# A change to a kernel

A Trainium2 kernel in raw Bass. Each change is traced through the code before it is run; then its result is given, and at the end why.

## The inputs

From the reference program:

~~~python
kernel_name = 'mk_cond_resid_d2_seqx_r4_dc1de0'
~~~

The reference program's inputs, by name, type and shape:

~~~text
x: float32 [16, 256, 256]
cond_64: float32 [16, 64]
mask_BxS_bf1: bool [16, 256]
L0_cond_g_norm: float32 [256]
L0_cond_Wq: float32 [256, 1024]
L0_cond_Wkv: float32 [256, 128]
L0_cond_q_scale: float32 [64]
L0_cond_k_scale: float32 [64]
L0_cond_null_attn_bias: float32 [16]
L0_cond_w0: float32 [1, 256]
L0_cond_b0: float32 [256]
L0_cond_g0: float32 [256]
L0_cond_w1: float32 [256, 256]
L0_cond_b1: float32 [256]
L0_cond_g1: float32 [256]
L0_cond_w2: float32 [256, 16]
L0_cond_b2: float32 [16]
L0_cond_Wout: float32 [1024, 256]
L0_cond_g_out: float32 [256]
L1_cond_wt: float32 [8, 256]
L1_cond_wg: float32 [8, 64]
L1_cond_w_gate: float32 [8, 256, 128]
L1_cond_w_up: float32 [8, 256, 128]
L1_cond_w_down: float32 [8, 128, 256]
L1_cond_sw_gate: float32 [256, 256]
L1_cond_sw_up: float32 [256, 256]
L1_cond_sw_down: float32 [256, 256]
~~~

## The kernel

This version passes the check below. Parts that the changes do not touch are left out, as marked.

~~~python
from contextlib import ExitStack
import numpy as np
import concourse.bass as bass
from concourse import mybir
ALU = mybir.AluOpType
ACT = mybir.ActivationFunctionType
AX = mybir.AxisListType.X
F32 = mybir.dt.float32
BF16 = mybir.dt.bfloat16
F32R = mybir.dt.float32r
U8 = mybir.dt.uint8
U32 = mybir.dt.uint32
I32 = mybir.dt.int32
P = 128
B, N, D = 16, 256, 256
HEADS, DH = 16, 64
PAIRS = HEADS // 2
KC = D // P
E, SHARED = 8, 2
BLOCKS = E + SHARED
COND = 64
NULL_ROWS = 64
TOK = 512
# ... lines 24 to 27 left out
STEPS = 4
ALL = GROUPS * STEPS
GH = 2 * STEPS
KVN = 2 * DH + HEADS
LN_EPS = 1e-5
# ... lines 33 to 35 left out
WB_RING = 2
FIRST_WEIGHTS = (1, 2, 0)
H_RING = 3
W_RING = 3
POOL_TILES = 1
TURN_LAG = 3
# ... lines 42 to 47 stand in the diff
WEIGH_AT = {2: 2, 3: 3, 4: 4, 6: 5, 8: 6, 10: 7, 12: 8, 14: 9}
FIRST, SECOND, WHOLE = range(0, 2), range(2, 4), range(0, 4)
# ... lines 50 to 53 left out
    te.matmul(dst, a_hi, b_hi, start=start, stop=False)
    te.matmul(dst, a_lo, b_hi, start=False, stop=False)
    return te.matmul(dst, a_hi, b_lo, start=False, stop=stop)
class Events:
    def __init__(self, sem, per, base=0):
        self.sem, self.per, self.base = sem, per, base
    def at(self, r, c):
        return r * self.per + (c + self.base)
def need(eng, ev, r, c):
    value = ev.at(r, c)
    if isinstance(value, int) and value <= ev.base:
        return
    eng.wait_ge(ev.sem, value)
def stand(eng, waited):
    eng.sem_inc(waited, 1)
class Chain:
# ... lines 70 to 73 left out
    def link(self, eng, ins):
        self.c += 1
        assert self.c <= self.ev.per
        ins.then_inc(self.ev.sem, 1)
        eng.wait_ge(self.ev.sem, self.ev.at(self.r, self.c))
    def end(self):
        assert self.c == self.ev.per, (self.c, self.ev.per)
def attention_moe(nc, x, condT, condR, mask, wq, wkv, wout, wgu, wdown, wt, wgT, gnorm,
                  rows, smalls, w1, w2, out):
# ... lines 83 to 89 stand in the diff
        def sb(name, shape, dt=F32):
            return ctx.enter_context(nc.sbuf_tensor(name, shape, dt))
        def ps(name, shape):
            return ctx.enter_context(nc.psum_tensor(name, shape, F32))
        def events(name, per, base=0):
            return Events(ctx.enter_context(nc.semaphore(name)), per, base)
        PARTS = ("hi", "lo")
        Wall = [sb(f"Wall_{part}", [P, KC, KVN + HEADS * DH], F32R) for part in PARTS]
        KV0, Q0 = 0, KVN
        WtP = sb("WtP", [P, KC, 2 * E], F32R)
        I2 = sb("I2", [2 * E, E])[:]
        Wout = [sb(f"Wout_{part}", [P, PAIRS, D], F32R) for part in PARTS]
        Wd = sb("Wd", [P, BLOCKS, D])
        Wt = sb("Wt", [P, KC, E])
        bias = sb("bias", [P, HEADS, N])
        null_bias = sb("null_bias", [P, HEADS])
        Unull = sb("Unull", [P, D])
        cond_logits = sb("cond_logits", [P, B, E])
        gout = sb("gout", [P, D])
        qk_scale = sb("qk_scale", [P, DH])
        ident = sb("ident", [P, P])
# ... lines 111 to 113 left out
        xin = sb("xin", [P, TILES, D])
        xres = sb("xres", [P, TILES, D])
        xnT = [sb(f"xnT_{part}", [P, KC, TOK], F32R) for part in PARTS]
# ... lines 117 to 121 left out
        T_SIZE = 2 * GH * (N + 1 + P + 1)
        work = sb("work", [P, T_SIZE])
# ... lines 124 to 157 left out
        Wb = sb("Wb", [P, WB_RING, TOK])
        LT = sb("LT", [2 * E, TOK])[:]
# ... lines 160 to 177 left out
        rows_b = flatb[:, 0:5 * D].rearrange("p (n d) -> p n d", n=5)
        w1s = flatb[:, 1280:1792].rearrange("p (c d) -> p c d", c=KC)
        ph = flatb[:, 1792:2304].rearrange("p (t d) -> p t d", t=2)
        pe = flatb[:, 2304:2816].rearrange("p (t d) -> p t d", t=2)
        phT = flatb[:, 2816:3328].rearrange("p (c n) -> p c n", c=KC)
        smalls_b = flatb[:, 3328:3584]
        w2s = flatb[:, 3584:3616].rearrange("p (c h) -> p c h", c=KC)
        misc = flatH[:, 0:512]
        vn_flat = flatH[:, 512:512 + PAIRS * NULL_ROWS]
        vn_cols = vn_flat.rearrange("p (q m) -> p q m", q=PAIRS)
        relbuf = flatH[0:HEADS, 1024:1024 + 2 * N]
        vnull = misc[:, 0:1]
        gn = misc[:, 1:3]
        pos = misc[:, 3:5]
        pst = misc[:, 8:20].rearrange("p (t s) -> p t s", t=2)
        pmv = misc[:, 20:24].rearrange("p (t s) -> p t s", t=2)
        pve = misc[:, 24:26]
        prs = misc[:, 26:28]
        nss = misc[:, 28:29]
        nrs = misc[:, 29:30]
        knull = misc[:, 32:96]
        relb = misc[:, 96:128].rearrange("p (t h) -> p t h", t=2)
        wnull = misc[:, 128:160]
        ones64 = misc[0:COND, 160:288]
        condx = misc[0:COND, 288:416].rearrange("p (b e) -> p b e", b=B)
        condTs = misc[0:COND, 416:432]
        wgTs = misc[0:COND, 432:440]
        knsq = misc[:, 440:441]
        posi = sb("posi", [P, 2], I32)
# ... lines 207 to 213 stand in the diff
        psT = ps("psT", [P, 2, 512])
        psO = ps("psO", [P, 512])
        psG = ps("psG", [P, 512])
        psY = ps("psY", [P, 2, 512])
        wo_banks = [psS[:, 0, 0:D], psS[:, 1, 0:D], psG[:, 0:D], psO[:, 0:D]]
        banks4 = [psT[:, 0, :], psT[:, 1, :], psS[:, 0, :], psS[:, 1, :]]
        def gate_bank(k, alone):
            return psT[:, k % 2, :] if alone else psG[:]
        def up_bank(k, alone):
            return psS[:, k % 2, :] if alone else psG[:]
        def value_bank(n):
            return psG if n >= LAST_VALUES and n % 2 == 0 else psO
# ... lines 226 to 231 stand in the diff
        ld_small = events("ld_small", 0)
        pre_v = events("pre_v", 0)
        pre_p = events("pre_p", 0)
        pre_t = events("pre_t", 0)
# ... lines 236 to 243 stand in the diff
        parts_out = [events(f"parts_out{i}", 0) for i in range(W_RING)]
        xin_in = events("xin_in", 16)
# ... lines 246 to 253 left out
        xnT_v = events("xnT_v", 3)
# ... lines 255 to 297 left out
        xnT_ps = events("xnT_ps", 2)
# ... lines 299 to 312 left out
        u_ps = events("u_ps", BLOCKS, W_RING)
        h_used = events("h_used", BLOCKS - 1)
# ... lines 315 to 323 stand in the diff
            need(eng, qs_done, r, t + 1)
            q3 = qs[t].rearrange("p (h d) -> p h d", h=HEADS)
            eng.tensor_tensor(q3, q3, rq[:, t, :].unsqueeze(2).to_broadcast([P, HEADS, DH]), ALU.mult) \
                .then_inc(done.sem, 1)
        @block.sync
        def _(sp):
            sp.sem_inc(wscr_in.sem, wscr_in.base)
# ... lines 331 to 347 stand in the diff
                sp.dma_start(xin[:], x_t[r]).then_inc(xin_in.sem, 16)
            def load_round(r):
                need(sp, mk_done, r - 1, 1)
                stand(sp, waited_sp)
                for i in range(2):
                    for a, b in ((0, N), (N, P)):
                        sp.dma_start(mask8[i * DH:i * DH + 1, :, a:a + b],
                                     mask[:, bass.ds(r * TOK, TOK)].rearrange("a (b j) -> a b j", b=BB)[:, :, 0:b]) \
# ... lines 356 to 358 left out
                sp.dma_start(xres[:], x_t[r]).then_inc(xres_in.sem, 16)
# ... lines 360 to 364 left out
            def experts(m):
# ... lines 366 to 373 left out
                for e in range(E):
# ... lines 375 to 377 left out
                    sp.dma_start(Wb[:, e % WB_RING, :], wscr.ap()[e:e + 1, :].to_broadcast([P, TOK])) \
                        .then_inc(wb_in[e % WB_RING].sem, 16)
                    if 1 <= e <= BLOCKS - 2 * W_RING:
                        load_weights(m, 2 * W_RING + e - 1)
            def store(m):
# ... lines 383 to 404 stand in the diff
                        sp.wait_ge(parts_done.sem, e - H_RING + 1)
                    sp.dma_start(H[:, e % H_RING, :], wgu[e].rearrange("p w c m -> p (w c m)")) \
# ... lines 407 to 431 left out
        def _(pool):
            pool.sem_inc(hw_done.sem, hw_done.base)
            pool.memset(ident[:], 0.0).then_inc(pre_p.sem, 1)
            pool.memset(neghalf[:], -0.5).then_inc(pre_p.sem, 1)
            pool.iota(posi[:], pattern=[[-P, 2]], base=N - 1, channel_multiplier=-1).then_inc(pre_p.sem, 1)
            pool.iota(iota8i[:], pattern=[[1, E]], base=0, channel_multiplier=0).then_inc(pre_p.sem, 1)
            pool.wait_ge(pre_p.sem, 4)
# ... lines 439 to 450 stand in the diff
                need(pool, ln_var, r, 1)
                pool.tensor_tensor(rstd[:], ve[:], neghalf[:, 0:TILES], ALU.pow).then_inc(rstd_done.sem, 1)
            def attention(r, moe, following):
# ... lines 454 to 460 left out
                for n in range(ALL):
# ... lines 462 to 470 left out
                    pool.tensor_tensor(T0[sl][:, hs, :], T0[sl][:, hs, :], rden[sl][:, 0, hs].unsqueeze(2)
                                       .to_broadcast([P, 2, P + 1]), ALU.mult).then_inc(norm_done.sem, 1)
# ... lines 473 to 476 left out
            def weigh(m, k):
                e = ORDER[k]
                need(pool, h_done, m, k + 1)
# ... lines 480 to 486 stand in the diff
            attention(ROUNDS - 1, ROUNDS - 2, None)
            for k in range(SHARED, BLOCKS):
# ... lines 489 to 513 stand in the diff
                                   psT[:, n, :].rearrange("p (t c) -> p t c", t=2)[:, :, 0:KVN], ACT.Copy) \
                        .then_inc(kvs_done.sem, 1)
            def attention(r, moe, following):
                if moe is not None:
                    route(moe)
                for t in range(TILES):
                    if t == 2 and moe is not None:
                        take_gate(moe, 0)
                    src = (psT if t % 2 == 0 else psS)[:, :, :].rearrange("p a c -> p (a c)")
# ... lines 523 to 528 stand in the diff
                        need(act, out_in, moe, 0)
                    act.activation(qs[t], src, ACT.Copy).then_inc(qs_done.sem, 1)
                    if t == 1:
# ... lines 532 to 534 left out
                        act.activation(KB[0][:, :, :], psO[:, :].rearrange("p (b j) -> p b j", b=BB),
                                       ACT.Copy).then_inc(kb_a.sem, 1)
# ... lines 537 to 542 left out
                for n in range(ALL + VALUE_LAG):
# ... lines 544 to 553 left out
                    if moe is None and 0 <= n - 2 < BLOCKS:
# ... lines 555 to 558 left out
                        act.activation(Wgu[:, e % W_RING, 0], H[:, e % H_RING, :].rearrange(
                            "p (w c m) -> p w c m", w=2, c=KC), ACT.Copy).then_inc(lead_done.sem, 1)
# ... lines 561 to 564 left out
            def turned_q(r, n):
                t, half = n // 2, n % 2
                need(act, qT_ps, r, n + 1)
                act.activation(qT[0][:, 4 * half:4 * half + 4, t * P:(t + 1) * P],
                               q_bank(n).rearrange("p (q i) -> p q i", q=4), ACT.Copy).then_inc(qT_a.sem, 1)
            def head_out(r, n):
                g, s = n // STEPS, n % STEPS
                need(act, pv_ps, r, n + 1)
                act.activation(qT[0][:, STEPS * (g % 2) + s, (g // 2) * N:(g // 2 + 1) * N], value_bank(n)[:, 0:N],
                               ACT.Copy).then_inc(o_lead.sem, 1)
            def exps(r, g, s):
# ... lines 576 to 578 left out
                for h in (2 * s, 2 * s + 1):
                    act.activation(T1[sl][:, h, :], T1[sl][:, h, :], ACT.Exp, scale=-1.0,
                                   bias=low[sl][:, 1, h:h + 1], accum_out=den[sl][:, 1, h:h + 1])
                need(act, s0_read, r, n + 1)
                for h in (2 * s, 2 * s + 1):
                    last = act.activation(T0[sl][:, h, :], T0[sl][:, h, :], ACT.Exp, scale=-1.0,
                                          bias=low[sl][:, 0, h:h + 1], accum_out=den[sl][:, 0, h:h + 1])
                last.then_inc(exp_done.sem, 1)
            def turned(r, n):
                need(act, pt1_ps, r, n + 1)
                need(act, pv_ps, r, n - 1)
                act.activation(PT[n % 2][:, :, P:3 * P], psT[:, 0, :].rearrange("p (h c) -> p h c", h=2),
                               ACT.Copy).then_inc(pt1_done.sem, 1)
            def route(m):
                for c, bank in ((0, psG), (1, psO)):
                    need(act, x1T_ps, m, c + 1)
                    act.activation(x1T[0][:, c, :], bank[:], ACT.Copy).then_inc(x1T_a.sem, 1)
            def logits(m):
                need(act, lt_ps, m, 1)
                need(act, wscr_in, m - 1, 16)
                act.activation(LT, psO[0:2 * E, :], ACT.Copy).then_inc(lt_done.sem, 1)
            def softmax(m):
                need(act, lg_done, m, 1)
                act.activation(lex[:], lgc[:], ACT.Exp, scale=0.5).then_inc(lex_done.sem, 1)
            def weights(m):
                need(act, wT_ps, m, 1)
                act.activation(WT, psO[0:E, :], ACT.Copy).then_inc(wT_done.sem, 1)
            def take_gate(m, k, alone=False):
                need(act, g_ps, m, k + 1)
# ... lines 608 to 614 stand in the diff
            attention(ROUNDS - 1, ROUNDS - 2, None)
# ... lines 616 to 624 left out
        def _(dve):
# ... lines 626 to 628 left out
            def pre(ins):
                count[0] += 1
                ins.then_inc(pre_v.sem, 1)
                dve.wait_ge(pre_v.sem, count[0])
                return count[0]
# ... lines 634 to 637 left out
            dve.wait_ge(pre_p.sem, 5)
            pre(dve.tensor_copy(pos, posi[:]))
            pre(dve.tensor_copy(iota8[:], iota8i[:]))
            def norm_stats(r):
                ch = vchain["ln1"]
                ch.start(r)
                need(dve, xin_in, r, 16)
                for t in range(TILES):
                    ins = dve.bn_stats(stats[:, t, :], xin[:, t, :])
                ch.link(dve, ins)
                stand(dve, waited)
                for t in range(TILES):
                    ins = dve.bn_aggr(mv[:, t, :], stats[:, t, :])
                ch.link(dve, ins)
                ch.end()
                dve.tensor_scalar(ve[:], mv[:, :, 1], LN_EPS, None, ALU.add).then_inc(ln_var.sem, 1)
            def norm_x(r):
                need(dve, rstd_done, r, 1)
                for t in range(TILES):
                    dve.tensor_scalar(xin[:, t, :], xin[:, t, :], mv[:, t, 0:1], rstd[:, t:t + 1],
# ... lines 658 to 667 stand in the diff
                        pre(dve.tensor_copy(
                            vn_flat[i * DH:(i + 1) * DH,
                                    first:first + (STEPS - 1) * (NULL_ROWS + 2) + 1:NULL_ROWS + 2],
                            vnull[i * DH:(i + 1) * DH, 0:1].to_broadcast([DH, STEPS])))
# ... lines 672 to 681 stand in the diff
            def null_columns():
                dve.wait_ge(w_scaled.sem, 2 * KC)
                for c in range(KC):
                    pre(dve.tensor_tensor(wprod, Wq_in[:, c, :].rearrange("p (h d) -> p h d", h=HEADS),
                                          knull.unsqueeze(1).to_broadcast([P, HEADS, DH]), ALU.mult))
                    pre(dve.tensor_reduce(wnull[:, c * HEADS:(c + 1) * HEADS], wprod, AX, ALU.add))
                pre(dve.tensor_copy(Wkvn_in[:, :, 2 * DH:], wnull.rearrange("p (c h) -> p c h", c=KC)))
            def kv_parts():
# ... lines 690 to 755 stand in the diff
                                      ALU.subtract).then_inc(xnT_v.sem, 1)
            def attention(r, moe, following):
# ... lines 758 to 760 left out
                ch.link(dve, dve.tensor_tensor(ksq[:], kvs[:, :, 0:DH], kvs[:, :, 0:DH], ALU.mult))
                ch.link(dve, dve.tensor_reduce(kss[:], ksq[:], AX, ALU.add))
# ... lines 763 to 769 stand in the diff
                ch.end()
                for i in range(2):
                    ins = dve.tensor_tensor(kd[:, :, i, :], kn[:], qk_scale[:].unsqueeze(1)
                                            .to_broadcast([P, TILES, DH]), ALU.mult)
                ins.then_inc(kd_done.sem, 1)
                need(dve, mask_in, r, 64)
                dve.tensor_scalar(MK[:], mask8[:], -BIG, BIG, ALU.mult, ALU.add).then_inc(mk_done.sem, 1)
# ... lines 777 to 782 stand in the diff
                                  KB[0][:, :, :].bitcast(F32), ALU.subtract).then_inc(kb_v.sem, 1)
                if moe is not None:
# ... lines 785 to 790 stand in the diff
                scale_q(dve, r, 1, qn_done)
# ... lines 792 to 801 left out
                if moe is not None:
                    leak(moe, 2)
# ... lines 804 to 811 stand in the diff
                        scores(r, n // STEPS, n % STEPS)
# ... lines 813 to 822 left out
                    if moe is None and 0 <= n - 3 < BLOCKS:
                        e = n - 3
                        dve.wait_ge(lead_done.sem, e + 1)
                        dve.tensor_tensor(Wgu[:, e % W_RING, 1], H[:, e % H_RING, :].rearrange(
                            "p (w c m) -> p w c m", w=2, c=KC), Wgu[:, e % W_RING, 0].bitcast(F32),
                            ALU.subtract).then_inc(parts_done.sem, 1)
# ... lines 829 to 850 left out
                for t, y in enumerate(wo_banks):
# ... lines 852 to 862 left out
                    dve.scalar_tensor_tensor(x1[:, t, :], x1[:, t, :], rstd2[:, t:t + 1], xres[:, t, :],
                                             ALU.mult, ALU.add).then_inc(x1_done.sem, 1)
# ... lines 865 to 926 left out
            def router_logits(m):
# ... lines 928 to 930 left out
                for i in range(BB):
                    ins = dve.tensor_tensor(
# ... lines 933 to 936 left out
            def router_shift(m):
                dve.tensor_tensor(lgc[:], lg[:], lgx[:].unsqueeze(2).to_broadcast([P, TILES, E]),
                                  ALU.subtract).then_inc(lg_done.sem, 1)
# ... lines 940 to 970 left out
            def x1_parts(m):
                for c, bank in ((0, psG), (1, psO)):
                    need(dve, x1T_a, m, c + 1)
                    dve.tensor_tensor(x1T[1][:, c, :], bank[:], x1T[0][:, c, :].bitcast(F32),
                                      ALU.subtract).then_inc(x1T_v.sem, 1)
            def leak(m, k):
                need(dve, gate_out, m, k + 1)
                dve.scalar_tensor_tensor(leaky[k % 2][:], leaky[k % 2][:], LEAKY, leaky[k % 2][:],
                                         ALU.mult, ALU.max).then_inc(leaky_done.sem, 1)
            def hidden(m, k, alone=False):
# ... lines 981 to 984 left out
                dve.tensor_tensor(H[:, k % H_RING, :], up_bank(k, alone), leaky[k % 2][:], ALU.mult) \
                    .then_inc(h_done.sem, 1)
            def sums(m, t):
# ... lines 988 to 994 stand in the diff
            attention(ROUNDS - 1, ROUNDS - 2, None)
# ... lines 996 to 1009 left out
        @block.tensor
# ... lines 1011 to 1044 stand in the diff
                    for t in range(TILES):
                        mm = te.transpose(psT[:, c, t * P:(t + 1) * P], xin[:, t, c * P:(c + 1) * P], ident[:])
                    mm.then_inc(xnT_ps.sem, 1)
            def keys(r):
                need(te, xnT_a, r, 1)
                need(te, xnT_v, r, 3)
                for t in range(TILES):
                    for c in range(KC):
                        mm = products(te, psT[:, t // 2, (t % 2) * 2 * P:(t % 2 + 1) * 2 * P],
                                      [part[:, c, t * P:(t + 1) * P] for part in xnT],
                                      [part[:, c, KV0:KV0 + 2 * P] for part in Wall], c == 0, c == KC - 1)
                    if t % 2 == 1:
                        mm.then_inc(kv_ps.sem, 1)
            def q_half(t, half):
                bank = psT if t % 2 == 0 else psS
                for c in range(KC):
                    mm = products(te, bank[:, half, :], [part[:, c, t * P:(t + 1) * P] for part in xnT],
# ... lines 1062 to 1068 left out
            def turn_q(r, n):
                t, half = n // 2, n % 2
# ... lines 1071 to 1078 left out
                for q in range(4):
                    mm = te.transpose(q_bank(n)[:, q * P:(q + 1) * P],
                                      qs[t][:, (4 * half + q) * P:(4 * half + q + 1) * P], ident[:])
                mm.then_inc(qT_ps.sem, 1)
            def attention(r, moe, following):
                need(te, x1_done, r - 1, TILES)
                if moe is not None:
# ... lines 1086 to 1093 stand in the diff
                    turn_logits(moe)
                need(te, kd_done, r, 1)
                for tt in range(TILES):
                    mm = te.transpose(psO[:, tt * P:(tt + 1) * P],
                                      kd[:, tt, :, :].rearrange("p a d -> p (a d)"), ident[:])
                mm.then_inc(kdT_ps.sem, 1)
                q_half(2, 1).then_inc(q_ps.sem, 1)
                if moe is not None:
# ... lines 1102 to 1108 stand in the diff
                    gate(moe, 1)
                for n in range(4):
# ... lines 1111 to 1216 left out
            def turn_x1(m):
                need(te, x1_done, m, TILES)
                need(te, ysum, m - 1, TILES)
                for c, bank in ((0, psG), (1, psO)):
                    for t in range(TILES):
                        mm = te.transpose(bank[:, t * P:(t + 1) * P], x1[:, t, c * P:(c + 1) * P], ident[:])
                    mm.then_inc(x1T_ps.sem, 1)
            def logits(m):
# ... lines 1225 to 1230 left out
                mm.then_inc(lt_ps.sem, 1)
            def turn_logits(m):
                need(te, lt_done, m, 1)
                need(te, ysum, m - 1, TILES)
                for t in range(TILES):
                    mm = te.matmul(psY[:, 0, t * E:(t + 1) * E], LT[:, t * P:(t + 1) * P], I2, start=(t == 0), stop=True,
                                   skip_group_check=True)
                mm.then_inc(lg_ps.sem, 1)
            def turn_weights(m):
                te.wait_ge(vchain["router"].ev.sem, vchain["router"].ev.at(m, vchain["router"].ev.per))
                for t in range(TILES):
                    mm = te.transpose(psO[0:E, t * P:(t + 1) * P], oh2[:, t, :], ident[:])
                mm.then_inc(wT_ps.sem, 1)
            def gate_up(m, k, w, bank):
                for c in range(KC):
                    mm = products(te, bank, [Wgu[:, k % W_RING, part, w, c, :] for part in range(2)],
# ... lines 1247 to 1261 left out
            def down(m, k, tiles):
# ... lines 1263 to 1268 left out
                for t in tiles:
                    mm = te.matmul(psY[:, t // 2, (t % 2) * D:(t % 2 + 1) * D],
                                   H[:, k % H_RING, t * P:(t + 1) * P], Wd[:, ORDER[k], :],
                                   start=(k == 0 and t % 2 == 0), stop=(k == BLOCKS - 1), skip_group_check=True)
                    if k == BLOCKS - 1:
# ... lines 1274 to 1285 stand in the diff
            attention(ROUNDS - 1, ROUNDS - 2, None)
            m = ROUNDS - 1
# ... lines 1288 to 1341 left out
~~~

## The check

Each version is built for the chip and then run in the instruction-level simulator with its race detector on. The run must end, and the outputs must be finite and agree with the reference within bounds. A version can fail by a data race, a semaphore race, a deadlock, NaN or inf, wrong values, a read of memory that it has not written, or a refusal by the build. The simulator fills memory that was never written with NaN and refuses most reads of bytes that still belong to an earlier tile.

## Change 1, to the kernel above

~~~diff
--- before.py
+++ after.py
@@ -42,6 +42,7 @@
 VALUE_LAG = 5
 NORM_AT = 8
 LAST_VALUES = 12
+BIAS_PARTS = 4
 UNITS_AT = {0: (4, 5), 2: (6, 7)}
 GATE_AT = {0: 3, 2: 4, 4: 5, 6: 6, 9: 7, 11: 8, 13: 9}
 UP_AT = {1: 3, 3: 4, 5: 5, 7: 6, 10: 7, 12: 8, 14: 9}
@@ -83,7 +84,7 @@
     wscr = nc.dram_tensor("wscr", (E, TOK), F32, kind="Internal")
     wexp = nc.dram_tensor("wexp", (BLOCKS, P, 2, 2, KC, P), F32, kind="Internal")
     bscr = nc.dram_tensor("bscr", (HEADS, 2 * N), F32, kind="Internal")
-    bscr2 = nc.dram_tensor("bscr2", (P, HEADS, N), F32, kind="Internal")
+    bscr2 = nc.dram_tensor("bscr2", (BIAS_PARTS, P, HEADS // BIAS_PARTS, N), F32, kind="Internal")
     x_t = x.rearrange("(r t p) d -> r p t d", t=TILES, p=P)
     out_t = out.rearrange("(r t p) d -> r p t d", t=TILES, p=P)
     with ExitStack() as ctx:
@@ -207,7 +208,8 @@
         iota8i = sb("iota8i", [P, E], I32)
         ksq0 = kn[:, 0, :]
         Wq_in = work[:, 0:KC * HEADS * DH].rearrange("p (c k) -> p c k", c=KC)
-        Wout_in = work[:, 2048:4096].rearrange("p (q d) -> p q d", q=PAIRS)
+        Wout_in = [half.rearrange("p (q d) -> p q d", q=PAIRS // 2) for half in
+                   (Wb[:, :, :].rearrange("p b t -> p (b t)"), work[:, T_SIZE - 4 * D:T_SIZE])]
         wprod = x1[:, :, :].rearrange("p t d -> p (t d)").rearrange("p (h d) -> p h d", h=HEADS)
         Wkvn_in = work[:, 4096:4096 + KC * KVN].rearrange("p (c k) -> p c k", c=KC)
         psS = ps("psS", [P, 2, 512])
@@ -226,6 +228,8 @@
         def q_bank(n):
             return banks4[n if n < 4 else n % 2]
         ld_rows = events("ld_rows", 0)
+        ld_null = events("ld_null", 0)
+        ld_kv = events("ld_kv", 0)
         ld_q = events("ld_q", 0)
         ld_out = events("ld_out", 0)
         ld_down = events("ld_down", 0)
@@ -236,8 +240,10 @@
         pre_a = events("pre_a", 0)
         w_scaled = events("w_scaled", 0)
         w_lead = events("w_lead", 0)
-        w_trail = events("w_trail", 0)
-        pre_d = events("pre_d", 0)
+        u_copied = events("u_copied", 0)
+        rel_out = events("rel_out", 0)
+        skewed = [events(f"skewed{i}", 0) for i in range(BIAS_PARTS)]
+        bias_in = [events(f"bias_in{i}", 0) for i in range(BIAS_PARTS)]
         wraw_in = [events(f"wraw_in{i}", 0) for i in range(H_RING)]
         lead_done = events("lead_done", 0)
         parts_done = events("parts_done", 0)
@@ -315,9 +321,9 @@
         down_ps = events("down_ps", TILES)
         waited = ctx.enter_context(nc.semaphore("waited"))
         waited_sp = ctx.enter_context(nc.semaphore("waited_sp"))
-        PRE_SMALL = 16 * 11
-        V_VAR0, V_CX, V_NSS, V_SILU0, V_ACT0, V_HT0 = 19, 26, 29, 32, 36, 37
-        V_VAR1, V_SILU1, V_ACT1, V_HT1, V_REL, V_RB, V_ALL = 48, 51, 54, 59, 64, 65, 65
+        PRE_SMALL = 16 * 8
+        V_MASK, V_VAR0, V_NSS, V_SILU0, V_ACT0, V_CX, V_KV, V_WALL = 2, 19, 22, 27, 29, 34, 43, 45
+        V_VAR1, V_SILU1, V_ACT1, V_REL, V_RB, V_WOUT = 51, 54, 55, 57, 58, 60
         block = ctx.enter_context(nc.Block())
         def scale_q(eng, r, t, done):
             need(eng, rq_done, r, t + 1)
@@ -331,17 +337,17 @@
             sp.sem_inc(out_in.sem, out_in.base)
             sp.dma_start(rows_b, rows[0:5, :].rearrange("n d -> (n d)").rearrange("(a m) -> a m", a=1)
                          .to_broadcast([P, 5 * D])).then_inc(ld_rows.sem, 16)
-            sp.dma_start(gout[:], rows[5:6, :].to_broadcast([P, D])).then_inc(ld_small.sem, 16)
-            sp.dma_start(smalls_b[:, 0:224], smalls.to_broadcast([P, 224])).then_inc(ld_small.sem, 16)
+            sp.dma_start(smalls_b[:, 0:224], smalls.to_broadcast([P, 224])).then_inc(ld_null.sem, 16)
+            sp.dma_start(gn, gnorm).then_inc(ld_kv.sem, 16)
+            sp.dma_start(Wkvn_in[:, :, 0:2 * DH], wkv).then_inc(ld_kv.sem, 16)
             sp.dma_start(w1s, w1).then_inc(ld_small.sem, 16)
-            sp.dma_start(w2s, w2).then_inc(ld_small.sem, 16)
             sp.dma_start(vnull[0:DH, :], condR[1:2, :].rearrange("a d -> d a")).then_inc(ld_small.sem, 16)
             sp.dma_start(vnull[DH:P, :], condR[1:2, :].rearrange("a d -> d a")).then_inc(ld_small.sem, 16)
-            sp.dma_start(gn, gnorm).then_inc(ld_small.sem, 16)
             sp.dma_start(condTs, condT).then_inc(ld_small.sem, 16)
             sp.dma_start(wgTs, wgT).then_inc(ld_small.sem, 16)
             sp.dma_start(Wt[:], wt).then_inc(ld_small.sem, 16)
-            sp.dma_start(Wkvn_in[:, :, 0:2 * DH], wkv).then_inc(ld_small.sem, 16)
+            sp.dma_start(w2s, w2).then_inc(ld_small.sem, 16)
+            sp.dma_start(gout[:], rows[5:6, :].to_broadcast([P, D])).then_inc(ld_small.sem, 16)
             def load_norm_x(r):
                 need(sp, xnT_ps, r - 1, 2)
                 stand(sp, waited_sp)
@@ -383,22 +389,23 @@
                 need(sp, ysum, m, TILES)
                 stand(sp, waited_sp)
                 sp.dma_start(out_t[m], yo).then_inc(out_in.sem, 16)
-            sp.dma_start(Wq_in, wq).then_inc(ld_q.sem, 16)
-            load_norm_x(0)
-            sp.wait_ge(pre_v.sem, 2)
+            sp.wait_ge(pre_v.sem, V_MASK)
             load_round(0)
-            sp.dma_start(Wout_in, wout).then_inc(ld_out.sem, 16)
             sp.dma_start(Wd[:], wdown).then_inc(ld_down.sem, 16)
             sp.wait_ge(pre_v.sem, V_RB)
-            sp.dma_start(bscr.ap(), relbuf).then_inc(pre_d.sem, 16)
-            sp.wait_ge(pre_d.sem, 16)
-            sp.dma_start(bscr2.ap().rearrange("p h j -> h p j"),
-                         bass.AP(tensor=bscr, offset=P - 1, ap=[[2 * N, HEADS], [-1, P], [1, N]])) \
-                .then_inc(pre_d.sem, 16)
-            sp.wait_ge(pre_d.sem, 32)
-            sp.dma_start(bias[:], bscr2.ap()).then_inc(pre_d.sem, 16)
+            sp.dma_start(bscr.ap(), relbuf).then_inc(rel_out.sem, 16)
+            sp.wait_ge(rel_out.sem, 16)
+            n = HEADS // BIAS_PARTS
+            for i in range(BIAS_PARTS + 1):
+                if i < BIAS_PARTS:
+                    sp.dma_start(bscr2.ap()[i].rearrange("p h j -> h p j"),
+                                 bass.AP(tensor=bscr, offset=P - 1 + n * i * 2 * N, ap=[[2 * N, n], [-1, P], [1, N]])) \
+                        .then_inc(skewed[i].sem, 16)
+                if i > 0:
+                    sp.wait_ge(skewed[i - 1].sem, 16)
+                    sp.dma_start(bias[:, n * (i - 1):n * i, :], bscr2.ap()[i - 1]).then_inc(bias_in[i - 1].sem, 16)
             load_norm_x(1)
-            sp.wait_ge(pre_v.sem, V_ALL)
+            sp.wait_ge(pre_v.sem, V_WOUT)
             for e in range(BLOCKS + 2):
                 if e < BLOCKS:
                     if e >= H_RING:
@@ -439,12 +446,7 @@
             pool.affine_select(out=ident[:], in_=ident[:], compare_op=ALU.not_equal, fill=1.0, base=0,
                                pattern=[[-1, P]], channel_multiplier=1).then_inc(pre_p.sem, 1)
             pool.wait_ge(pre_p.sem, 5)
-            for k, out_, in_ in ((V_VAR0, prs, pve), (V_NSS, nrs, nss), (V_VAR1, prs, pve)):
-                if k == V_VAR1:
-                    for n, (src, hi, lo) in enumerate(((Wout_in, Wout[0][:], Wout[1][:]),
-                                                       (Wq_in, *(part[:, :, Q0:] for part in Wall)))):
-                        pool.wait_ge(w_lead.sem, n + 1)
-                        pool.tensor_tensor(lo, src, hi.bitcast(F32), ALU.subtract).then_inc(w_trail.sem, 1)
+            def prologue_pow(k, out_, in_):
                 pool.wait_ge(pre_v.sem, k)
                 pool.tensor_tensor(out_, in_, neghalf[:, 0:out_.shape[-1]], ALU.pow).then_inc(pre_p.sem, 1)
             def norm_x(r):
@@ -480,7 +482,10 @@
                 need(pool, wb_in[e % WB_RING], m, 16 * (e // WB_RING + 1))
                 pool.tensor_tensor(H[:, k % H_RING, :], H[:, k % H_RING, :], Wb[:, e % WB_RING, :], ALU.mult) \
                     .then_inc(hw_done.sem, 1)
+            prologue_pow(V_VAR0, prs, pve)
             norm_x(0)
+            prologue_pow(V_NSS, nrs, nss)
+            prologue_pow(V_VAR1, prs, pve)
             attention(0, None, 1)
             with pool.Fori(1, ROUNDS - 1) as r:
                 attention(r, r - 1, r + 1)
@@ -489,25 +494,42 @@
                 weigh(ROUNDS - 1, k)
         @block.scalar
         def _(act):
-            act.wait_ge(ld_small.sem, PRE_SMALL)
+            act.dma_start(xin[:], x_t[0]).then_inc(xin_in.sem, 16)
+            act.dma_start(Wq_in, wq).then_inc(ld_q.sem, 16)
+            act.wait_ge(ld_kv.sem, 32)
             for c in range(KC):
                 act.activation(Wkvn_in[:, c, 0:2 * DH], Wkvn_in[:, c, 0:2 * DH], ACT.Copy,
                                scale=gn[:, c:c + 1]).then_inc(w_scaled.sem, 1)
             act.wait_ge(ld_q.sem, 16)
+            for half in range(2):
+                act.dma_start(Wout_in[half], wout[:, half * 4:half * 4 + 4, :]).then_inc(ld_out.sem, 16)
             for c in range(KC):
                 act.activation(Wq_in[:, c, :], Wq_in[:, c, :], ACT.Copy, scale=gn[:, c:c + 1]) \
                     .then_inc(w_scaled.sem, 1)
-            act.wait_ge(pre_v.sem, V_SILU0)
-            act.activation(pe, ph, ACT.Exp, scale=-1.0).then_inc(pre_a.sem, 1)
-            act.wait_ge(ld_out.sem, 16)
-            act.activation(Wout[0][:], Wout_in, ACT.Copy).then_inc(w_lead.sem, 1)
-            act.wait_ge(w_scaled.sem, 2 * KC)
-            act.activation(Wall[0][:, :, Q0:], Wq_in, ACT.Copy).then_inc(w_lead.sem, 1)
-            act.wait_ge(pre_v.sem, V_SILU1)
-            act.activation(pe, ph, ACT.Exp, scale=-1.0).then_inc(pre_a.sem, 1)
-            def keys(r):
+            def positions_tanh(v):
+                act.wait_ge(pre_v.sem, v)
+                act.activation(pe, ph, ACT.Tanh, scale=0.5).then_inc(pre_a.sem, 1)
+            def positions_turned(t):
+                act.wait_ge(pre_t.sem, t)
+                act.activation(phT.rearrange("p c n -> p (c n)"), psG[:], ACT.Copy, scale=0.5).then_inc(pre_a.sem, 1)
+            positions_tanh(V_SILU0)
+            for c in range(KC):
+                act.wait_ge(w_scaled.sem, KC + c + 1)
+                act.activation(Wall[0][:, c, Q0:], Wq_in[:, c, :], ACT.Copy).then_inc(w_lead.sem, 1)
+            positions_turned(1)
+            def keys(r, first=False):
                 need(act, xnT_ps, r, 1)
                 act.activation(xnT[0][:, 0, :], psT[:, 0, :], ACT.Copy).then_inc(xnT_a.sem, 1)
+                if first:
+                    need(act, xnT_ps, r, 2)
+                    act.activation(xnT[0][:, 1, :], psT[:, 1, :], ACT.Copy).then_inc(xnT_v.sem, 1)
+                    act.wait_ge(pre_t.sem, 4)
+                    act.activation(cond_logits[:].rearrange("p b e -> p (b e)"), psY[:, 1, 0:B * E], ACT.Copy) \
+                        .then_inc(u_copied.sem, 1)
+                    act.activation(Unull[0:NULL_ROWS, :], psO[0:NULL_ROWS, 0:D], ACT.Copy).then_inc(u_copied.sem, 1)
+                    for half in range(2):
+                        act.activation(Wout[0][:, half * 4:half * 4 + 4, :], Wout_in[half], ACT.Copy) \
+                            .then_inc(w_lead.sem, 1)
                 for n in range(2):
                     need(act, kv_ps, r, n + 1)
                     act.activation(kvs[:, 2 * n:2 * n + 2, :],
@@ -523,6 +545,10 @@
                     need(act, q_ps, r, t + 1)
                     need(act, qss_done, r, t)
                     act.activation(sq, src, ACT.Square).then_inc(sq_done.sem, 1)
+                    if moe is None and t == 0:
+                        positions_tanh(V_SILU1)
+                    if moe is None and t == 1:
+                        positions_turned(5)
                     if t == 2 and moe is not None:
                         softmax(moe)
                     if t == 1 and moe is not None:
@@ -608,7 +634,7 @@
                 need(act, h_done, m, max(k - 1, 0))
                 act.activation(leaky[k % 2][:], gate_bank(k, alone), ACT.Copy) \
                     .then_inc(gate_out.sem, 1)
-            keys(0)
+            keys(0, True)
             attention(0, None, 1)
             with act.Fori(1, ROUNDS - 1) as r:
                 attention(r, r - 1, r + 1)
@@ -658,10 +684,16 @@
                                       ALU.subtract, ALU.mult).then_inc(xn_done.sem, 1)
             b2_b, nb_b, qs_b, ks_b, kn_b = (smalls_b[:, a:b] for a, b in
                                             ((0, 16), (16, 32), (32, 96), (96, 160), (160, 224)))
+            def null_inputs():
+                dve.wait_ge(ld_null.sem, 16)
+                pre(dve.tensor_tensor(ksq0, kn_b, kn_b, ALU.mult))
+                pre(dve.tensor_reduce(knsq, ksq0, AX, ALU.add))
+                n = pre(dve.tensor_scalar(nss, knsq, 1e-24, None, ALU.max))
+                assert n == V_NSS, n
+                pre(dve.scalar_tensor_tensor(qk_scale[:], qs_b, -8.0, ks_b, ALU.mult, ALU.mult))
+                pre(dve.tensor_scalar(null_bias[:], nb_b, -1.0, None, ALU.mult))
             def small_inputs():
                 dve.wait_ge(ld_small.sem, PRE_SMALL)
-                pre(dve.tensor_scalar(null_bias[:], nb_b, -1.0, None, ALU.mult))
-                pre(dve.scalar_tensor_tensor(qk_scale[:], qs_b, -8.0, ks_b, ALU.mult, ALU.mult))
                 for a in range(PAIRS // STEPS):
                     for i in range(2):
                         first = (STEPS * NULL_ROWS + 32) * a + i
@@ -672,10 +704,6 @@
                 n = pre(dve.tensor_tensor(condx, condTs.unsqueeze(2).to_broadcast([COND, B, E]),
                                           wgTs.unsqueeze(1).to_broadcast([COND, B, E]), ALU.mult))
                 assert n == V_CX, n
-                pre(dve.tensor_tensor(ksq0, kn_b, kn_b, ALU.mult))
-                pre(dve.tensor_reduce(knsq, ksq0, AX, ALU.add))
-                n = pre(dve.tensor_scalar(nss, knsq, 1e-24, None, ALU.max))
-                assert n == V_NSS, n
             def null_key():
                 dve.wait_ge(pre_p.sem, 7)
                 pre(dve.scalar_tensor_tensor(knull, kn_b, nrs, qk_scale[:], ALU.mult, ALU.mult))
@@ -690,66 +718,72 @@
                 for src, hi, lo in ((Wkvn_in, *(part[:, :, KV0:Q0] for part in Wall)),
                                     (Wt[:], WtP[:, :, 0:E], WtP[:, :, E:2 * E])):
                     pre(dve.tensor_copy(hi, src))
-                    pre(dve.tensor_tensor(lo, src, hi.bitcast(F32), ALU.subtract))
-            def others():
-                dve.wait_ge(pre_t.sem, 3)
-                pre(dve.tensor_copy(cond_logits[:].rearrange("p b e -> p (b e)"), psG[:, 0:B * E]))
-                dve.wait_ge(pre_t.sem, 4)
-                pre(dve.tensor_tensor(I2, ident[0:2 * E, 0:E], ident[0:2 * E, E:2 * E], ALU.add))
-                pre(dve.tensor_copy(Unull[0:NULL_ROWS, :], psY[0:NULL_ROWS, 0, 0:D]))
+                    n = pre(dve.tensor_tensor(lo, src, hi.bitcast(F32), ALU.subtract))
+                assert n == V_KV, n
+            def positions_stats(v):
+                for t in range(2):
+                    pre(dve.bn_stats(pst[:, t, :], ph[:, t, :]))
+                    pre(dve.bn_aggr(pmv[:, t, :], pst[:, t, :]))
+                n = pre(dve.tensor_scalar(pve, pmv[:, :, 1], LN_EPS, None, ALU.add))
+                assert n == v, n
+            def positions_norm(p, row, v):
+                dve.wait_ge(pre_p.sem, p)
+                for t in range(2):
+                    pre(dve.tensor_scalar(ph[:, t, :], ph[:, t, :], pmv[:, t, 0:1], prs[:, t:t + 1],
+                                          ALU.subtract, ALU.mult))
+                n = pre(dve.tensor_tensor(ph, ph, rows_b[:, row, :].unsqueeze(1).to_broadcast([P, 2, D]), ALU.mult))
+                assert n == v, n
+            def positions_act(a, v):
+                dve.wait_ge(pre_a.sem, a)
+                n = pre(dve.scalar_tensor_tensor(ph, pe, 1.0, ph, ALU.add, ALU.mult))
+                assert n == v, n
+            def positions_second():
+                dve.wait_ge(pre_t.sem, 2)
+                pre(dve.tensor_tensor(ph, psY[:, 0, :].rearrange("p (t d) -> p t d", t=2),
+                                      rows_b[:, 3, :].unsqueeze(1).to_broadcast([P, 2, D]), ALU.add))
+                positions_stats(V_VAR1)
+            def relative():
+                dve.wait_ge(pre_t.sem, 6)
+                pre(dve.tensor_tensor(relb, psY[:, 0, 0:32].rearrange("p (t h) -> p t h", t=2),
+                                      b2_b.unsqueeze(1).to_broadcast([P, 2, HEADS]), ALU.add))
+                n = pre(dve.tensor_scalar(relb, relb, -1.0, None, ALU.mult))
+                assert n == V_REL, n
+            def relative_turned():
+                dve.wait_ge(pre_t.sem, 7)
+                n = pre(dve.tensor_copy(relbuf[:, 0:N], psG[0:HEADS, 0:N]))
+                assert n == V_RB, n
+            def wall_trail():
+                for c in range(KC):
+                    dve.wait_ge(w_lead.sem, c + 1)
+                    n = pre(dve.tensor_tensor(Wall[1][:, c, Q0:], Wq_in[:, c, :], Wall[0][:, c, Q0:].bitcast(F32),
+                                              ALU.subtract))
+                assert n == V_WALL, n
+            def wout_trail():
+                for half in range(2):
+                    cols = (slice(None), slice(half * 4, half * 4 + 4))
+                    dve.wait_ge(w_lead.sem, KC + half + 1)
+                    n = pre(dve.tensor_tensor(Wout[1][cols], Wout_in[half], Wout[0][cols].bitcast(F32), ALU.subtract))
+                assert n == V_WOUT, n
             dve.wait_ge(ld_rows.sem, 16)
             for t in range(2):
                 pre(dve.scalar_tensor_tensor(ph[:, t, :], rows_b[:, 0, :], pos[:, t:t + 1], rows_b[:, 1, :],
                                              ALU.mult, ALU.add))
-            for layer in range(2):
-                for t in range(2):
-                    pre(dve.bn_stats(pst[:, t, :], ph[:, t, :]))
-                    pre(dve.bn_aggr(pmv[:, t, :], pst[:, t, :]))
-                n = pre(dve.tensor_scalar(pve, pmv[:, :, 1], LN_EPS, None, ALU.add))
-                assert n == (V_VAR0, V_VAR1)[layer], n
-                if layer == 0:
-                    small_inputs()
-                dve.wait_ge(pre_p.sem, (6, 8)[layer])
-                for t in range(2):
-                    pre(dve.tensor_scalar(ph[:, t, :], ph[:, t, :], pmv[:, t, 0:1], prs[:, t:t + 1],
-                                          ALU.subtract, ALU.mult))
-                n = pre(dve.tensor_tensor(ph, ph, rows_b[:, 2 + 2 * layer, :].unsqueeze(1)
-                                          .to_broadcast([P, 2, D]), ALU.mult))
-                assert n == (V_SILU0, V_SILU1)[layer], n
-                if layer == 0:
-                    null_key()
+            positions_stats(V_VAR0)
+            norm_stats(0)
+            null_inputs()
+            positions_norm(6, 2, V_SILU0)
+            norm_x(0)
+            null_key()
+            positions_act(1, V_ACT0)
+            small_inputs()
+            null_columns()
+            kv_parts()
+            def keys(r, first=False):
+                need(dve, xnT_ps, r, 2)
+                if first:
+                    need(dve, xnT_v, r, 1)
                 else:
-                    norm_stats(0)
-                dve.wait_ge(pre_a.sem, 1 + layer)
-                pre(dve.tensor_scalar(pe, pe, 1.0, None, ALU.add))
-                pre(dve.reciprocal(pe, pe))
-                n = pre(dve.tensor_tensor(ph, ph, pe, ALU.mult))
-                assert n == (V_ACT0, V_ACT1)[layer], n
-                if layer == 1:
-                    kv_parts()
-                dve.wait_ge(pre_t.sem, (1, 5)[layer])
-                n = pre(dve.tensor_copy(phT.rearrange("p c n -> p (c n)"), psS[:, layer, :]))
-                assert n == (V_HT0, V_HT1)[layer], n
-                if layer == 0:
-                    null_columns()
-                else:
-                    others()
-                    norm_x(0)
-                dve.wait_ge(pre_t.sem, (2, 6)[layer])
-                if layer == 0:
-                    pre(dve.tensor_tensor(ph, psT[:, 0, :].rearrange("p (t d) -> p t d", t=2),
-                                          rows_b[:, 3, :].unsqueeze(1).to_broadcast([P, 2, D]), ALU.add))
-                else:
-                    pre(dve.tensor_tensor(relb, psT[:, 1, 0:32].rearrange("p (t h) -> p t h", t=2),
-                                          b2_b.unsqueeze(1).to_broadcast([P, 2, HEADS]), ALU.add))
-                    n = pre(dve.tensor_scalar(relb, relb, -1.0, None, ALU.mult))
-                    assert n == V_REL, n
-            dve.wait_ge(pre_t.sem, 7)
-            n = pre(dve.tensor_copy(relbuf[:, 0:N], psO[0:HEADS, 0:N]))
-            assert n == V_RB == V_ALL, n
-            def keys(r):
-                need(dve, xnT_ps, r, 2)
-                dve.tensor_copy(xnT[0][:, 1, :], psT[:, 1, :]).then_inc(xnT_v.sem, 1)
+                    dve.tensor_copy(xnT[0][:, 1, :], psT[:, 1, :]).then_inc(xnT_v.sem, 1)
                 for c, ev in ((0, xnT_a), (1, xnT_v)):
                     need(dve, ev, r, 1)
                     dve.tensor_tensor(xnT[1][:, c, :], psT[:, c, :], xnT[0][:, c, :].bitcast(F32),
@@ -763,7 +797,12 @@
                 dve.tensor_scalar(kss[:], kss[:], 1e-24, None, ALU.max).then_inc(kss_done.sem, 1)
                 if moe is not None:
                     x1_parts(moe)
+                else:
+                    dve.tensor_tensor(I2, ident[0:2 * E, 0:E], ident[0:2 * E, E:2 * E], ALU.add)
+                    positions_norm(8, 4, V_SILU1)
                 sum_q(r, 0)
+                if moe is None:
+                    positions_act(3, V_ACT1)
                 need(dve, rk_done, r, 1)
                 ch.link(dve, dve.tensor_tensor(kn[:], kvs[:, :, 0:DH], rk[:].unsqueeze(2)
                                                .to_broadcast([P, TILES, DH]), ALU.mult))
@@ -777,6 +816,8 @@
                 sum_q(r, 1)
                 if moe is not None:
                     router_logits(moe)
+                else:
+                    relative()
                 need(dve, kdT_ps, r, 1)
                 need(dve, kb_a, r, 1)
                 dve.tensor_tensor(KB[1][:, :, :], psO[:, :].rearrange("p (b j) -> p b j", b=BB),
@@ -785,6 +826,8 @@
                     router_shift(moe)
                     leak(moe, 0)
                     hidden(moe, 0)
+                if moe is None:
+                    relative_turned()
                 sum_q(r, 2)
                 if moe is not None:
                     router_best(moe)
@@ -804,8 +847,10 @@
                     hidden(moe, 2)
                 null_parts(r)
                 if moe is None:
-                    dve.wait_ge(pre_d.sem, 48)
+                    wout_trail()
                 for n in range(ALL + VALUE_LAG):
+                    if moe is None and n in range(0, 2 * BIAS_PARTS, 2):
+                        dve.wait_ge(bias_in[n // 2].sem, 16)
                     if n < ALL:
                         if n % STEPS == 0:
                             null_scores(r, n // STEPS)
@@ -988,7 +1033,9 @@
                 need(dve, down_ps, m, t // 2 * 2 + 2)
                 dve.tensor_tensor(yo[:, t, :], x1[:, t, :], psY[:, t // 2, (t % 2) * D:(t % 2 + 1) * D],
                                   ALU.add).then_inc(ysum.sem, 1)
-            keys(0)
+            keys(0, True)
+            wall_trail()
+            positions_second()
             attention(0, None, 1)
             with dve.Fori(1, ROUNDS - 1) as r:
                 attention(r, r - 1, r + 1)
@@ -1011,34 +1058,33 @@
         def _(te):
             te.sem_inc(u_ps.sem, u_ps.base)
             te.wait_ge(pre_p.sem, 5)
-            for layer in range(2):
-                te.wait_ge(pre_v.sem, (V_ACT0, V_ACT1)[layer])
+            def positions_turn(v):
+                te.wait_ge(pre_v.sem, v)
                 for t in range(2):
                     for c in range(KC):
-                        mm = te.transpose(psS[:, layer, c * N + t * P:c * N + (t + 1) * P],
-                                          ph[:, t, c * P:(c + 1) * P], ident[:])
+                        mm = te.transpose(psG[:, c * N + t * P:c * N + (t + 1) * P], ph[:, t, c * P:(c + 1) * P], ident[:])
                 mm.then_inc(pre_t.sem, 1)
-                te.wait_ge(pre_v.sem, (V_HT0, V_HT1)[layer])
-                w, n = ((w1s, D), (w2s, HEADS))[layer]
-                te.wait_ge(ld_small.sem, PRE_SMALL)
+            def positions_product(a, w, n):
+                te.wait_ge(pre_a.sem, a)
                 for t in range(2):
                     for c in range(KC):
-                        mm = te.matmul(psT[:, layer, t * n:(t + 1) * n], phT[:, c, t * P:(t + 1) * P],
+                        mm = te.matmul(psY[:, 0, t * n:(t + 1) * n], phT[:, c, t * P:(t + 1) * P],
                                        w[:, c, :], start=(c == 0), stop=(c == KC - 1))
                 mm.then_inc(pre_t.sem, 1)
-                if layer == 0:
-                    te.wait_ge(pre_v.sem, V_CX)
-                    te.matmul(psG[:, 0:B * E], ones64, condx.rearrange("p b e -> p (b e)"), start=True,
-                              stop=True).then_inc(pre_t.sem, 1)
-                    te.wait_ge(ld_out.sem, 16)
-                    for p in range(PAIRS):
-                        mm = te.matmul(psY[0:NULL_ROWS, 0, 0:D], vn_cols[:, p, :], Wout_in[:, p, :],
-                                       start=(p == 0), stop=(p == PAIRS - 1))
-                    mm.then_inc(pre_t.sem, 1)
-            te.wait_ge(pre_v.sem, V_REL)
-            for t in range(2):
-                mm = te.transpose(psO[0:HEADS, t * P:(t + 1) * P], relb[:, t, :], ident[:])
-            mm.then_inc(pre_t.sem, 1)
+            def relative_turn():
+                te.wait_ge(pre_v.sem, V_REL)
+                for t in range(2):
+                    mm = te.transpose(psG[0:HEADS, t * P:(t + 1) * P], relb[:, t, :], ident[:])
+                mm.then_inc(pre_t.sem, 1)
+            def null_products():
+                te.wait_ge(pre_v.sem, V_CX)
+                te.matmul(psY[:, 1, 0:B * E], ones64, condx.rearrange("p b e -> p (b e)"), start=True,
+                          stop=True).then_inc(pre_t.sem, 1)
+                te.wait_ge(ld_out.sem, 32)
+                for p in range(PAIRS):
+                    mm = te.matmul(psO[0:NULL_ROWS, 0:D], vn_cols[:, p, :], Wout_in[p // 4][:, p % 4, :],
+                                   start=(p == 0), stop=(p == PAIRS - 1))
+                mm.then_inc(pre_t.sem, 1)
             def turn_x(r):
                 need(te, xn_done, r, TILES)
                 for c in range(KC):
@@ -1086,8 +1132,12 @@
                     turn_x1(moe)
                 q_half(1, 0)
                 q_half(1, 1).then_inc(q_ps.sem, 1)
+                if moe is None:
+                    positions_turn(V_ACT1)
                 need(te, qs_done, r, 1)
                 q_half(2, 0)
+                if moe is None:
+                    positions_product(4, w2s, HEADS)
                 if moe is not None:
                     logits(moe)
                     gate(moe, 0)
@@ -1102,7 +1152,11 @@
                     up(moe, 0)
                 need(te, qs_done, r, 2)
                 q_half(3, 0)
+                if moe is None:
+                    relative_turn()
                 q_half(3, 1).then_inc(q_ps.sem, 1)
+                if moe is None:
+                    te.wait_ge(ld_down.sem, 16)
                 need(te, kb_a, r, 1)
                 need(te, kb_v, r, 1)
                 if moe is not None:
@@ -1274,12 +1328,17 @@
                         mm.then_inc(down_ps.sem, 1)
                 if k < BLOCKS - 1 and tiles[-1] == TILES - 1:
                     mm.then_inc(h_used.sem, 1)
+            te.wait_ge(pre_p.sem, 5)
+            positions_turn(V_ACT0)
             turn_x(0)
-            te.wait_ge(pre_v.sem, V_ALL)
-            te.wait_ge(w_trail.sem, 2)
-            te.wait_ge(ld_down.sem, 16)
+            te.wait_ge(ld_small.sem, PRE_SMALL)
+            positions_product(2, w1s, D)
+            null_products()
+            te.wait_ge(pre_v.sem, V_KV)
             keys(0)
+            te.wait_ge(pre_v.sem, V_WALL)
             q_first(0)
+            te.wait_ge(u_copied.sem, 2)
             attention(0, None, 1)
             with te.Fori(1, ROUNDS - 1) as r:
                 attention(r, r - 1, r + 1)
~~~

### Trace

1. The diff, in order.
- BIAS_PARTS = 4, and `bscr2` becomes (4, P, 4, N).
- `Wout_in` becomes two halves, in `Wb` and in `work[:, T_SIZE - 4 * D:T_SIZE]`.
- New semaphores `ld_null`, `ld_kv`, `u_copied`, `rel_out`, `skewed`, `bias_in`; `w_trail` and `pre_d` go. PRE_SMALL is 128 and every V_ constant but V_VAR0 is new.
- Sync: loads reordered and split, skewed bias in four parts. The x, wq and wout loads move to the scalar queue.
- Pool: the weight subtracts go, the pow calls interleave with `norm_x(0)`.
- Scalar: Tanh form of silu, `phT` copies, leads of `Wall` and `Wout`, cond and Unull copies.
- Vector: prologue split into functions, `wall_trail` and `wout_trail` added, second position layer inside attention(0).
- Tensor: position work now in psG and psY, null product in psO, `keys(0)` behind V_KV, `q_first(0)` behind V_WALL.

2. Do the `pre` counts meet the asserts? The unchanged V_VAR0 of 19 covers the left-out calls. Then null_inputs: 22 (V_NSS), 24. positions_norm: 27. null_key 28, positions_act 29. small_inputs: four copies 33, condx 34. null_columns 39, kv_parts 43, wall_trail 45. positions_second 46 plus five is 51. In attention: 54, 55, 57, 58, then wout_trail 60. All agree.

3. Load counts. `ld_small` now has w1s, vnull twice, condTs, wgTs, Wt, w2s, gout: 8 × 16 = 128. `ld_kv` reaches 32, `ld_out` 32. `gn` is read by scalar after `act.wait_ge(ld_kv.sem, 32)`. These match.

4. Space of the halves. T_SIZE = 2·8·(257+129) = 6176, so the second half is 5152:6176. `Wq_in` is 0:2048 and `Wkvn_in` 4096:4384, so there is no overlap. The first half fills `Wb` exactly: 2·512 = 4·256. Whether `qs` or `sq` share `work` is in lines left out.

5. Silu by Tanh: (tanh(h/2) + 1)·h, then `scale=0.5` in `positions_turned`, is h·sigmoid(h). The values are right. `pre_a` runs 1 to 4, matching product waits 2 and 4 and act waits 1 and 3.

6. PSUM in the prologue. psG is written at pre_t 1 and read by scalar before pre_a 2, which the tensor engine awaits. psY bank 0 is read by vector while psY bank 1 is read by scalar: separate banks. psO and psY bank 1 are freed by `te.wait_ge(u_copied.sem, 2)`. The later psG turn waits for pre_v 55, and the relative turn follows pre_a 4. These are ordered.

7. Can attention(0) block? Tensor issues q_ps 2, then the turn at 55. Vector reaches 54 after pool's pow at 51, scalar squares t=0 and makes tanh, vector reaches 55. Scalar at t=1 turns pre_t 5 into pre_a 4, tensor gives pre_t 6, vector 57, tensor pre_t 7. No cycle appears.

8. Bias parts. Each holds four heads. Steps 0, 2, 4, 6 wait on parts 0 to 3, and step n of the first two groups appears to take pair n, heads 2n and 2n+1, going by `STEPS * (g % 2) + s` in `head_out`. The body of scores is left out. The source offset n·i·2N selects the right rows of bscr.

9. `I2` is now written with no increment. The next vector instructions increment semaphores, and the Trainium skill's tensor-engine page ("TensorE: Matmul & The Clock Gate") states the vector queue is strict FIFO. The reader is `turn_logits` in a later round, far behind vector increments.

10. xnT in `keys(0, True)`. Scalar gives xnT_a 1 and xnT_v 1; vector does `need(dve, xnT_v, r, 1)` before its own two increments, total 3. The increments are ordered.

11. What does `keys(0)` read of `Wall`, given that it waits only for V_KV = 43? The moving operand is `[part[:, c, KV0:KV0 + 2 * P] for part in Wall]`, columns 0:256 of both parts. But `KVN = 2 * DH + HEADS` = 144, so Q0 = 144. kv_parts writes `part[:, :, KV0:Q0]`, columns 0:144 only. Columns 144:256 belong to the query weights.

12. Who writes columns 144:256? In `Wall[0]` it is scalar, `act.activation(Wall[0][:, c, Q0:], ...)`, ahead of scalar's xnT_a increment in the same queue, which tensor awaits; that part is ordered. In `Wall[1]` it is vector in wall_trail, `pre(dve.tensor_tensor(Wall[1][:, c, Q0:], ...))`, counts 44 and 45.

13. Is that writer before the reader by any other wait? Vector order is kv_parts (43), `keys(0, True)` (xnT_v 3), then `wall_trail()`. Tensor's waits for `keys(0)` are pre_v 43, xnT_a 1 and xnT_v 3, all met before wall_trail starts. V_WALL stands only ahead of `q_first(0)`. The old code waited on V_ALL and w_trail 2 before keys, which covered the whole of Wall; that wait has gone.

14. First trip: t=0, c=0. `te.matmul(dst, a_hi, b_lo, ...)` is the third product and reads Wall[1][:, 0, 0:256], just as vector begins writing Wall[1][:, 0, 144:1168], about 1024 elements per partition. c=1 of `Wall[1]` is written later still, so tensor can reach those columns unwritten. Scalar copies only `[:, :, 0:KVN]`, so psT columns 144:256 of each block stay out of the keys. The q product overwrites those banks. Outputs may therefore be right, but the two accesses remain unordered.

15. Remaining: `wout_trail` precedes the scores, and the H loads wait for V_WOUT = 60, behind the last reads of misc and vn_flat. bias writes wait for 58, after rows_b, w2s and smalls_b were read. Nothing further is found.

16. Ranking. The unordered pair on `Wall_lo` columns 144:256, tensor reading in `keys(0)` against vector writing in `wall_trail`, exists on every schedule and is met early in round 0. A never-written read of the same bytes is the same fault seen otherwise, second in likelihood. The forecast is a data race reported there.

Verdict before the run: it fails with a data race (chance of passing: 5 in 100).

### Result

The version read memory that it had not written, or went out of bounds.

~~~text
RuntimeError: Attempt to read data for sbuf tensor Wall_lo (id: 7) accessed memory that's partially uninitialized
~~~

## Trying a fix

Steps 11 to 14 found this fault. `Wall_lo` is `Wall[1]`; "partially uninitialized" fits columns 0:144 written and 144:256 not, when `keys(0)` passes V_KV = 43. The repair makes both parts complete at V_WALL = 45 before `keys(0)`, leaving its product width unchanged.

~~~diff
--- before.py
+++ after.py
@@ -1335,7 +1335,6 @@
             positions_product(2, w1s, D)
             null_products()
-            te.wait_ge(pre_v.sem, V_KV)
+            te.wait_ge(pre_v.sem, V_WALL)
             keys(0)
-            te.wait_ge(pre_v.sem, V_WALL)
             q_first(0)
             te.wait_ge(u_copied.sem, 2)
~~~

Count 45 follows both `wall_trail` writes, and each waits for scalar's lead of the same chunk, so all columns of both parts exist. Vector reaches 45 through `turn_x(0)` and scalar's copies, none of which needs `keys(0)`, so no cycle arises. No count or space changes. The remaining risk is a second fault hidden by this early stop, such as an overlap of `Wout_in` with tiles placed in left-out lines. Chance of passing: 76 in 100.

The patched version passed the check.

The run confirms that `keys(0)` behind `V_WALL` reads no unwritten bytes and that no cycle or race shows; the patched version was not run on a chip. The patch cures the fault with more order than needed: `keys(0)` now also waits for columns 256:1168, which it does not read, and gives up its overlap with `wall_trail`. A narrower repair would subtract columns 144:256 in `kv_parts`, behind a wait for `w_lead` at 2, and start `wall_trail` at column 256. The forecast's overlap of `Wout_in` was a guess at left-out lines.

## Why change 1 failed

The deciding rule is in the check: a version fails by "a read of memory that it has not written", whether or not the results are used. Before the change, `te.wait_ge(pre_v.sem, V_ALL)` and `te.wait_ge(w_trail.sem, 2)` placed every write of both parts of `Wall` before `keys(0)`.

On a chip (not run) the printed code points to no harm. Each output column of `lhsT.T @ rhs` uses its own `rhs` column, scalar copies only `[:, :, 0:KVN]`, and the q products restart those banks after `V_WALL`.

The trace in hindsight. Steps 11 to 14 reached the cause. The error is in step 16, which ranked the unordered pair first and called the unwritten read "second in likelihood".

Steps 12 and 13 already had the deciding order. Step 14 then reasoned that the outputs might still be right, and step 16 that the report would be a race. The stated check does not excuse a read whose results are discarded. The wait `need(te, xnT_v, r, 3)` can be met before the vector queue starts the missing write, and in the run the unwritten read was the thing reported.

Steps 2 and 3 hold on recount, with `V_KV` at 43 and `V_WALL` at 45. The unordered pair is absent from the patched version as well: both writes of `wall_trail` are counted by the wait that now stands before `keys(0)`.

To carry over. When one wait over a whole weight tensor is split into waits per part, compare each reader's full column range with the columns written by its new count. If the missing columns have no earlier writer at all and the reader can run before their first write, the check can stop at an unwritten read instead of a race, even where the results are thrown away.
